# A change to a kernel

A Trainium2 kernel in Tile for eight cores. Each change is traced through the code before it is run; then its result is given, and at the end why.

## The inputs

From the reference program:

~~~python
kernel_name = 'mk_prb_d1_jaxref_r8_a50ee6'
~~~

The reference program's inputs, by name, type and shape, before any split over the cores:

~~~text
L0_attn_x: bfloat16 [4, 512, 128]
L0_attn_ln1_g: bfloat16 [128]
L0_attn_ln1_b: bfloat16 [128]
L0_attn_ln2_g: bfloat16 [128]
L0_attn_ln2_b: bfloat16 [128]
L0_attn_W_qkv: bfloat16 [128, 384]
L0_attn_W_O: bfloat16 [128, 128]
L0_attn_b_O: bfloat16 [128]
L0_attn_W_ug: bfloat16 [128, 256]
L0_attn_b_ug: bfloat16 [256]
L0_attn_B_w: bfloat16 [128, 128]
L0_attn_A: bfloat16 [128]
L0_attn_C_w: bfloat16 [128, 128]
L0_attn_mlp_W1: bfloat16 [128, 512]
L0_attn_mlp_b1: bfloat16 [512]
L0_attn_mlp_W2: bfloat16 [512, 128]
L0_attn_mlp_b2: bfloat16 [128]
L0_ffn_router_ln_w: bfloat16 [128]
L0_ffn_router_ln_b: bfloat16 [128]
L0_ffn_router_w: bfloat16 [128, 8]
L0_ffn_router_b: bfloat16 [8]
L0_ffn_exp_ln_w: bfloat16 [8, 128]
L0_ffn_exp_ln_b: bfloat16 [8, 128]
L0_ffn_w1: bfloat16 [8, 128, 512]
L0_ffn_b1: bfloat16 [8, 512]
L0_ffn_w2: bfloat16 [8, 512, 128]
L0_ffn_b2: bfloat16 [8, 128]
L0_ffn_out_ln_w: bfloat16 [128]
L0_ffn_out_ln_b: bfloat16 [128]
~~~

## The kernel

This version passes the check below.

~~~python
import numpy as np
import ml_dtypes
import concourse.bass as bass
from concourse import mybir
A = mybir.ActivationFunctionType
ALU = mybir.AluOpType
AX = mybir.AxisListType
BF = mybir.dt.bfloat16
F32 = mybir.dt.float32
U32 = mybir.dt.uint32
ET = mybir.EngineType
EPS = 1e-5
NEG = -1.0e30
def input_shard_spec():
    return {"L0_attn_x": (("core_a", "core_b"), None, None)}
def _tables():
    c = np.arange(128)
    ident = np.eye(128, dtype=np.float32)
    qsel = (c[:, None] % 32 == c[None, :] % 32).astype(np.float32)
    hmask = ((c[:, None] // 8) % 4 == np.arange(4)[None, :]).astype(np.float32)
    iota = np.tile(np.arange(8, dtype=np.float32)[None, :], (128, 1))
    j = np.arange(512)
    sel = -(c[:, None] % 32 == 2 * (j[None, :] // 128) + (j[None, :] % 128) // 64).astype(np.float32)
    cst = np.concatenate([qsel, hmask, iota], axis=1)
    q = c[:, None] % 32
    kk = np.arange(64)[None, :]
    band = (kk > q) & (kk <= q + 32)
    m = np.where(band, 0.0, NEG).astype(np.float32)
    m0 = np.where(band & (kk >= 32), 0.0, NEG).astype(np.float32)
    dyn = np.zeros((2, 128, 1026), np.float32)
    for h in range(2):
        for b in range(8):
            dyn[h, :, b * 64:(b + 1) * 64] = m0 if (h == 0 and b == 0) else m
        dyn[h, :, 512] = float(h)
        dyn[h, 0:32, 514:1026] = dyn[h, 0:32, 0:512]
        dyn[h, 32:64, 514:1026] = sel[0:32]
    bf = ml_dtypes.bfloat16
    return ident.astype(bf), cst.astype(bf), dyn.astype(bf)
def kernel(tc, ins, outs):
    nc = tc.nc
    I = {k.replace("L0_", ""): v for k, v in ins.items()}
    out = outs[0]
    id_np, cst_np, dyn_np = _tables()
    id_d = nc.inline_tensor(id_np, name="id_tab")
    cst_d = nc.inline_tensor(cst_np, name="cst_tab")
    dyn_d = nc.inline_tensor(dyn_np, name="dyn_tab")
    PE, ACT, DVE, POOL, SP = nc.tensor, nc.scalar, nc.vector, nc.gpsimd, nc.sync
    with tc.sbuf_pool(name="sb", bufs=1) as sb, tc.psum_pool(name="ps", bufs=1) as ps, \
            tc.manual_schedule(engines={ET.PE, ET.Activation, ET.DVE, ET.Pool, ET.SP}):
        def T(shape, dt, name):
            return sb.tile(shape, dt, name=name)
        def bank(tag, bufs, shape=(128, 512), dt=F32, name=None):
            return ps.tile(list(shape), dt, tag=tag, bufs=bufs, name=name or tag)
        def vrow(k):
            return I[k].rearrange("(a d) -> a d", a=1)
        pid = SP.partition_id()
        half = pid % 2
        x0 = I["attn_x"][0]
        x_t = T([128, 4, 128], BF, "x_t")
        ident = T([128, 128], BF, "ident")
        rows1 = T([128, 128], BF, "rows1")
        rowsB = T([128, 128], BF, "rowsB")
        rowsC = T([128, 128], BF, "rowsC")
        b1r = T([128, 512], BF, "b1r")
        mb1r = T([128, 512], BF, "mb1r")
        epst = T([128, 6], F32, "epst")
        mx = [T([128, 32], BF, f"mx{g}") for g in range(4)]
        rq = [T([64, 128], BF, f"rq{g}") for g in range(4)]
        wide = T([128, 512], BF, "wide")
        cst = T([128, 140], BF, "cst")
        DVE.memset(wide[:], 0.0)
        DVE.memset(rows1[:], 0.0)
        DVE.memset(rowsB[:], 0.0)
        DVE.memset(epst[:, 0:1], EPS)
        DVE.memset(epst[:, 1:2], EPS * EPS)
        DVE.memset(epst[:, 2:4], -0.5)
        DVE.memset(epst[:, 4:5], float(np.log(2.0)))
        DVE.memset(rowsC[:], 0.0)
        DVE.memset(b1r[:], 0.0)
        DVE.memset(mb1r[:], 0.0)
        for g in range(4):
            DVE.memset(mx[g][:], 0.0)
        RB = dict(rlw=0, rlb=1, A=2, b_ug=3, ew=5, eb=13)
        RC = dict(ln2_g=0, ln2_b=1, b_O=2, mb2=3, rb=4)
        ACT.dma_start(out=x_t[:, 0:2, :], in_=x0[0:256, :].rearrange("(p a) d -> p a d", a=2))
        ACT.dma_start(out=ident[:], in_=id_d[:, :])
        ACT.dma_start(out=rows1[0:1, :], in_=vrow("attn_ln1_g"))
        ACT.preload_act_table_set("natural_log_exp_and_others")
        SP.dma_start(out=x_t[:, 2:4, :], in_=x0[bass.ds(half * 256, 256), :].rearrange("(p a) d -> p a d", a=2))
        SP.dma_start(out=rows1[1:2, :], in_=vrow("attn_ln1_b"))
        wqkv = T([128, 384], BF, "wqkv")
        SP.dma_start(out=wqkv[:], in_=I["attn_W_qkv"][:, :])
        SP.dma_start(out=cst[:], in_=cst_d[:, :])
        dyn = T([128, 1026], BF, "dyn")
        SP.dma_start(out=dyn[:], in_=dyn_d[bass.ds(half, 1), :, :].rearrange("a p f -> p (a f)"))
        POOL.dma_start(out=rowsB[0:1, :], in_=vrow("ffn_router_ln_w"))
        POOL.dma_start(out=rowsB[1:2, :], in_=vrow("ffn_router_ln_b"))
        POOL.dma_start(out=rowsB[5:13, :], in_=I["ffn_exp_ln_w"][:, :])
        POOL.dma_start(out=rowsB[13:21, :], in_=I["ffn_exp_ln_b"][:, :])
        POOL.dma_start(out=rowsB[2:3, :], in_=vrow("attn_A"))
        POOL.dma_start(out=rowsB[3:5, :], in_=I["attn_b_ug"].rearrange("(a d) -> a d", d=128))
        wug = T([128, 256], BF, "wug")
        SP.dma_start(out=wug[:], in_=I["attn_W_ug"][:, :])
        bw = T([128, 128], BF, "bw")
        SP.dma_start(out=bw[:], in_=I["attn_B_w"][:, :])
        rw_b = T([128, 8], BF, "rw_b")
        SP.dma_start(out=rw_b[:], in_=I["ffn_router_w"][:, :])
        SP.dma_start(out=b1r[0:8, :], in_=I["ffn_b1"][:, :])
        w1 = T([128, 8, 512], BF, "w1")
        w2 = T([128, 8, 4, 128], BF, "w2")
        w1v = I["ffn_w1"].rearrange("e h i -> h e i")
        w2v = I["ffn_w2"].rearrange("e (p c) h -> p e c h", c=4)
        def ldw1(e):
            SP.dma_start(out=w1[:, e:e + 2, :], in_=w1v[:, e:e + 2, :])
        def ldw2(e):
            SP.dma_start(out=w2[:, e:e + 2], in_=w2v[:, e:e + 2])
        ldw1(0)
        SP.dma_start(out=rowsC[4:5, 0:8], in_=vrow("ffn_router_b"))
        wo = T([128, 128], BF, "wo")
        SP.dma_start(out=wo[:], in_=I["attn_W_O"][:, :])
        cwc = T([128, 2, 128], BF, "cwc")
        SP.dma_start(out=cwc[:, 0, :], in_=I["attn_C_w"][:, :])
        SP.dma_start(out=rowsC[2:3, :], in_=vrow("attn_b_O"))
        ldw1(2)
        SP.dma_start(out=rowsC[0:1, :], in_=vrow("attn_ln2_g"))
        SP.dma_start(out=rowsC[1:2, :], in_=vrow("attn_ln2_b"))
        SP.dma_start(out=rowsC[3:4, :], in_=vrow("attn_mlp_b2"))
        ldw2(0)
        b2t = T([8, 128], BF, "b2t")
        SP.dma_start(out=b2t[:], in_=I["ffn_b2"][:, :])
        ldw1(4)
        SP.dma_start(out=mb1r[0:1, :], in_=vrow("attn_mlp_b1"))
        mw1 = T([128, 512], BF, "mw1")
        SP.dma_start(out=mw1[:], in_=I["attn_mlp_W1"][:, :])
        ldw2(2)
        mw2 = T([128, 4, 128], BF, "mw2")
        SP.dma_start(out=mw2[:], in_=I["attn_mlp_W2"].rearrange("(p c) h -> p c h", c=4))
        ldw1(6)
        ldw2(4)
        ldw2(6)
        owb = T([128, 2, 128], BF, "owb")
        SP.dma_start(out=owb[:, 0, :], in_=vrow("ffn_out_ln_w").to_broadcast([128, 128]))
        SP.dma_start(out=owb[:, 1, :], in_=vrow("ffn_out_ln_b").to_broadcast([128, 128]))
        va = T([128, 4, 16, 2, 9], BF, "va")
        st = T([128, 4, 6], F32, "st")
        mv = T([128, 4, 2], F32, "mv")
        rA = T([128, 4], F32, "rA")
        r1 = T([128, 2], F32, "r1")
        xhf = T([128, 2, 128], F32, "xhf")
        xhb = T([128, 2, 128], BF, "xhb")
        identf = T([128, 128], F32, "identf")
        POOL.tensor_copy(identf[:], ident[:])
        POOL.memset(va[:], 0.0)
        POOL.memset(va[0:64, :, :, 0, 8], 1.0)
        POOL.memset(va[64:128, :, :, 1, 8], 1.0)
        cf = T([128, 12], F32, "cf")
        POOL.tensor_copy(cf[:], cst[:, 128:140])
        hmask, iota = cf[:, 0:4], cf[:, 4:12]
        qsel = cst[:, 0:128]
        wdr = T([128, 128], BF, "wdr")
        rwf = T([128, 8], F32, "rwf")
        flag = T([128, 1], F32, "flag")
        def stats(h):
            for t in (2 * h, 2 * h + 1):
                DVE.bn_stats(st[:, t, :], x_t[:, t, :])
            for t in (2 * h, 2 * h + 1):
                DVE.bn_aggr(mv[:, t, :], st[:, t, :])
            lnv = T([128, 2], F32, f"lnv{h}")
            ACT.activation(lnv[:], mv[:, 2 * h:2 * h + 2, 1], A.Ln, scale=1.0 + EPS, bias=epst[:, 1:2])
            ACT.activation(rA[:, 2 * h:2 * h + 2], lnv[:], A.Exp, scale=-0.5)
        stats(0)
        stats(1)
        for t in (1, 0):
            DVE.tensor_scalar(xhb[:, t, :], x_t[:, t, :], mv[:, t, 0:1], rA[:, t:t + 1], op0=ALU.subtract, op1=ALU.mult)
        Sg = [bank("a", 4, (128, 512), F32, f"S{g}") for g in range(4)]
        for _ in range(9):
            PE.matmul(Sg[3][:], wide[:, 0:128], wide[:], start=True, stop=True)
        colp = bank("m", 2, (128, 128), BF, "colp")
        PE.transpose(colp[:], rows1[:], ident[:])
        cols1 = T([128, 2], F32, "cols1")
        xTp = bank("h", 2, (128, 2, 128), BF, "xTp")
        for t in (1, 0):
            PE.transpose(xTp[:, t, :], xhb[:, t, :], ident[:])
        xTo = bank("h", 2, (128, 2, 128), F32, "xTo")
        DVE.tensor_copy(cols1[:], colp[:, 0:2])
        for t in range(2):
            DVE.tensor_scalar(xhf[:, t, :], x_t[:, 2 + t, :], mv[:, 2 + t, 0:1], rA[:, 2 + t:3 + t], op0=ALU.subtract, op1=ALU.mult)
            PE.transpose(xTo[:, t, :], xhf[:, t, :], identf[:])
        xa = T([128, 512], BF, "xa")
        nat = lambda ap: ap.rearrange("p (q a) -> p a q", a=2)
        ACT.activation(nat(xa[:, 0:256]), xTp[:], A.Identity, scale=cols1[:, 0:1], bias=cols1[:, 1:2])
        DVE.tensor_scalar(nat(xa[:, 256:512]), xTo[:], cols1[:, 0:1], cols1[:, 1:2], op0=ALU.mult, op1=ALU.add)
        xhT = T([128, 256], BF, "xhT")
        ACT.copy(xhT[:], xTo[:].rearrange("p a q -> p (a q)"))
        for _ in range(2):
            PE.matmul(Sg[3][:], wide[:, 0:128], wide[:], start=True, stop=True)
        for g in range(4):
            POOL.tensor_copy(rq[g][0:32, :], qsel[0:32, :])
        POOL.tensor_tensor(wdr[:], bw[:], wug[:, 0:128], op=ALU.add)
        POOL.tensor_copy(flag[:], dyn[:, 512:513])
        POOL.tensor_copy(rwf[:], rw_b[:])
        def dummy(t, n):
            o = t[:].rearrange("p a b -> p (a b)") if len(t.shape) == 3 else t[:]
            for _ in range(n):
                PE.matmul(o, wide[:, 0:128], wide[:], start=True, stop=True)
        def col(name, j=0):
            return cols[:, RB[name] + j:RB[name] + j + 1]
        ib = lambda r: ident[:, r:r + 1].to_broadcast([128, 128])
        qp = bank("m", 2, (128, 256), F32, "qp")
        PE.matmul(qp[:], wqkv[:, 0:128], xa[:, 256:512], start=True, stop=True)
        kp = bank("m", 2, (128, 288), F32, "kp")
        PE.matmul(kp[:], wqkv[:, 128:256], xa[:, 224:512], start=True, stop=True)
        qeA = T([128, 4, 4, 32], BF, "qeA")
        qeB = T([128, 4, 4, 32], BF, "qeB")
        qv = qp[:].rearrange("p (b q) -> p b q", q=32)
        kT = T([128, 288], BF, "kT")
        for h4 in range(4):
            ACT.mul(qeA[:, :, h4, :], qv[:, 0:4], hmask[:, h4:h4 + 1])
        DVE.tensor_tensor(qeB[:], qv[:, 4:8].unsqueeze(2).to_broadcast([128, 4, 4, 32]), hmask.unsqueeze(1).unsqueeze(3).to_broadcast([128, 4, 4, 32]), op=ALU.mult)
        DVE.tensor_copy(kT[:], kp[:])
        def qe(gs, b):
            t = qeA if b < 4 else qeB
            return t[gs, b % 4, :, :].rearrange("p h q -> p (h q)")
        vp = bank("h", 2, (128, 4, 128), F32, "vp")
        for b in range(8):
            c0 = (b % 2) * 64
            PE.matmul(vp[c0:c0 + 64, b // 2, :], xa[:, 224 + 32 * b:288 + 32 * b], wqkv[:, 256:384], start=True, stop=True, tile_position=(0, c0))
        dummy(Sg[3], 2)
        for g in range(4):
            gs = slice(32 * g, 32 * g + 32)
            PE.matmul(Sg[g][:], qsel[gs, :], dyn[gs, 0:512], start=True, stop=False, tile_position=(32 * g, 0))
        for b in range(8):
            for g in range(4):
                gs = slice(32 * g, 32 * g + 32)
                PE.matmul(Sg[g][:, b * 64:(b + 1) * 64], qe(gs, b), kT[gs, b * 32:b * 32 + 64], start=False, stop=(b == 7), tile_position=(32 * g, 0))
        for i in range(2):
            rs = slice(64 * i, 64 * i + 64)
            ACT.copy(va[rs, :, :, i, 0:8], vp[rs, :, :].rearrange("p b (h d) -> p b h d", d=8))
        xes, hes = {}, {}
        def prep(e):
            xe = sb.tile([128, 256], BF, tag="xe", bufs=8, name=f"xe{e}")
            POOL.tensor_scalar(xe[:], xhT[:], col("ew", e), col("eb", e), op0=ALU.mult, op1=ALU.add)
            hes[e] = sb.tile([128, 4, 256], BF, tag="he", bufs=8, name=f"he{e}")
            xes[e] = xe
        def up(e, j, hp=None):
            if hp is None:
                hp = bank("h", 2, (128, 2, 256), F32, "hp")
            on_act = (2 * e + j) % 8 in (1, 3, 5, 6, 7)
            for c in range(2):
                cc = 2 * j + c
                if not on_act:
                    PE.matmul(hp[:, c, :], b1r[:, cc::4], ident[:, e:e + 1].to_broadcast([128, 256]), start=True, stop=False)
                PE.matmul(hp[:, c, :], w1[:, e, cc::4], xes[e][:], start=on_act, stop=True)
            if on_act:
                for c in range(2):
                    cc = 2 * j + c
                    ACT.activation(hes[e][:, cc, :], hp[:, c, :], A.Gelu, bias=b1c[:, cc, e:e + 1])
            else:
                ACT.activation(hes[e][:, 2 * j:2 * j + 2, :], hp[:], A.Gelu)
        pT = T([128, 4, 4, 128], BF, "pT")
        Tg, mxps = [], []
        def st_a(g):
            gs = slice(32 * g, 32 * g + 32)
            Tg.append(bank("a", 4, (128, 4, 128), F32, f"ST{g}"))
            for b in range(8):
                c0 = (b % 2) * 64
                PE.matmul(Tg[g][c0:c0 + 64, b // 2, :], kT[gs, b * 32:b * 32 + 64], qe(gs, b), start=(b < 2), stop=False, tile_position=(32 * g, c0))
            mxp = bank("m", 2, (128, 128), F32, f"mxp{g}")
            PE.matmul(mxp[32:64, :], mx[g][:], ident[:], start=True, stop=True, tile_position=(0, 32))
            ACT.copy(rq[g][32:64, :], mxp[32:64, :])
        def st_b(g):
            for p in range(4):
                PE.matmul(Tg[g][:, p, :], dyn[0:64, 514 + p * 128:642 + p * 128], rq[g][:], start=False, stop=(p == 3), tile_position=(0, 0))
            ACT.activation(pT[:, g, :, :], Tg[g][:], A.Exp, scale=float(8 ** -0.5))
        ovs = []
        def pv(g):
            if not ovs:
                ovs.append(bank("a", 4, (128, 16, 2, 9), F32, "ov"))
            for h4 in range(4):
                for p in range(4):
                    h = 4 * g + h4
                    PE.matmul(ovs[0][32 * p:32 * p + 32, h], pT[:, g, p, h4 * 32:h4 * 32 + 32], va[:, p, h], start=True, stop=True, tile_position=(0, 32 * p))
        for g in range(4):
            DVE.tensor_reduce(mx[g][:, 0:8], Sg[g][:].rearrange("p (b k) -> p b k", k=64), axis=AX.X, op=ALU.max)
            if g == 0:
                colBp = bank("h", 2, (128, 128), BF, "colBp")
                PE.transpose(colBp[:], rowsB[:], ident[:])
                cols = T([128, 21], F32, "cols")
                DVE.tensor_copy(cols[:], colBp[:, 0:21])
                dp = bank("m", 2, (128, 512), F32, "dp")
                PE.matmul(dp[:], wdr[:], xa[:], start=True, stop=True)
                dr = T([128, 512], F32, "dr")
                ACT.activation(dr[:], dp[:], A.Identity, bias=col("b_ug"))
                hp00 = bank("h", 2, (128, 2, 256), F32, "hp00")
                prep(0)
            if g == 1:
                xr = T([128, 256], F32, "xr")
                DVE.tensor_scalar(xr[:], xTo[:].rearrange("p a q -> p (a q)"), col("rlw"), col("rlb"), op0=ALU.mult, op1=ALU.add)
                prep(1)
            st_a(g)
            dummy(hp00, 1)
            if g:
                st_b(g - 1)
        sT0 = T([128, 256], F32, "sT0")
        s0 = T([128, 1], F32, "s0")
        sT = T([128, 256], BF, "sT")
        DVE.tensor_tensor_scan(sT0[:], col("A").to_broadcast([128, 256]), dr[:, 0:256], 0.0, op0=ALU.mult, op1=ALU.add)
        DVE.tensor_scalar(s0[:], sT0[:, 255:256], flag[:], None, op0=ALU.mult)
        DVE.tensor_tensor_scan(sT[:], col("A").to_broadcast([128, 256]), dr[:, 256:512], s0[:], op0=ALU.mult, op1=ALU.add)
        POOL.tensor_scalar(cwc[:, 1, :], cwc[:, 0, :], -1.0, None, op0=ALU.mult)
        up(0, 0, hp00)
        pv(0)
        st_b(3)
        pv(1)
        pv(2)
        lnv1 = T([128, 2], F32, "lnv1")
        ACT.activation(lnv1[:], mv[:, 2:4, 1], A.Ln, scale=1.0, bias=epst[:, 0:1])
        ACT.activation(r1[:], lnv1[:], A.Exp, scale=-0.5, bias=epst[:, 4:5])
        ACT.preload_act_table_set("gelu_and_others")
        gp = bank("m", 2, (128, 2, 128), F32, "gp")
        for t in range(2):
            PE.matmul(gp[:, t, :], xa[:, 256 + t:512:2], wug[:, 128:256], start=True, stop=False)
            PE.matmul(gp[:, t, :], ib(RB["b_ug"] + 1), rowsB[:], start=False, stop=True)
        th = T([128, 2, 128], F32, "th")
        ACT.activation(th[:], gp[:], A.Tanh, scale=0.5)
        pv(3)
        b1p = bank("m", 2, (128, 4, 8), F32, "b1p")
        for c in range(4):
            PE.matmul(b1p[:, c, :], b1r[:, c::4], ident[:, 0:8], start=True, stop=True)
        b1c = T([128, 4, 8], F32, "b1c")
        lp = bank("m", 2, (128, 2, 8), F32, "lp")
        for t in range(2):
            PE.matmul(lp[:, t, :], xr[:, t * 128:(t + 1) * 128], rwf[:], start=True, stop=False)
            PE.matmul(lp[:, t, :], ib(RC["rb"]), rowsC[:, 0:8], start=False, stop=True)
        xn2 = T([128, 2, 128], BF, "xn2")
        for t in range(2):
            DVE.tensor_scalar(xn2[:, t, :], x_t[:, 2 + t, :], mv[:, 2 + t, 0:1], r1[:, t:t + 1], op0=ALU.subtract, op1=ALU.mult)
        DVE.tensor_copy(b1c[:], b1p[:])
        ov = ovs[0]
        rec = T([128, 16, 2], F32, "rec")
        DVE.reciprocal(rec[:], ov[:, :, :, 8])
        ob = T([128, 2, 128], BF, "ob")
        pm = [bank("a", 4, (128, 2, 128), F32, f"pm{t}") for t in range(2)]
        for t in range(2):
            PE.matmul(pm[t][:].rearrange("p a d -> p (a d)"), sT[:, t::2], cwc[:].rearrange("p a d -> p (a d)"), start=True, stop=False)
            PE.matmul(pm[t][:], ib(RC["b_O"]), rowsC[:].unsqueeze(1).to_broadcast([128, 2, 128]), start=False, stop=False)
            PE.matmul(pm[t][:, 0, :], ident[:], xn2[:, t, :], start=False, stop=False)
        oTp = bank("m", 2, (128, 256), BF, "oTp")
        for t in range(2):
            DVE.tensor_tensor(ob[:, t, :].rearrange("p (h d) -> p h d", d=8), ov[:, :, t, 0:8], rec[:, :, t].unsqueeze(2).to_broadcast([128, 16, 8]), op=ALU.mult)
            PE.transpose(oTp[:, t * 128:(t + 1) * 128], ob[:, t, :], ident[:])
        oT = T([128, 256], BF, "oT")
        DVE.tensor_copy(oT[:].rearrange("p (c b q) -> p b c q", b=2, q=32), oTp[:].rearrange("p (b c q) -> p b c q", b=2, q=32))
        up(0, 1)
        for t in range(2):
            PE.matmul(pm[t][:], oT[:, t::2], wo[:].unsqueeze(1).to_broadcast([128, 2, 128]), start=False, stop=True)
        for e in range(2, 8):
            prep(e)
        up(1, 0)
        x1 = T([128, 2, 128], F32, "x1")
        st2 = T([128, 2, 6], F32, "st2")
        mv2 = T([128, 2, 2], F32, "mv2")
        rr2 = T([128, 2], F32, "rr2")
        for t in range(2):
            DVE.tensor_tensor(x1[:, t, :], pm[t][:, 1, :], th[:, t, :], op=ALU.mult)
            DVE.tensor_tensor(x1[:, t, :], pm[t][:, 0, :], x1[:, t, :], op=ALU.add)
            DVE.bn_stats(st2[:, t, :], x1[:, t, :])
            DVE.bn_aggr(mv2[:, t, :], st2[:, t, :])
            DVE.tensor_scalar(rr2[:, t:t + 1], mv2[:, t, 1:2], 4.0 * EPS, None, op0=ALU.add)
            POOL.tensor_tensor(rr2[:, t:t + 1], rr2[:, t:t + 1], epst[:, 2:3], op=ALU.pow)
        colCp = bank("m", 2, (128, 128), BF, "colCp")
        PE.transpose(colCp[:], rowsC[:], ident[:])
        colC = T([128, 2], F32, "colC")
        DVE.tensor_copy(colC[:], colCp[:, 0:2])
        lg = T([128, 2, 8], F32, "lg")
        DVE.tensor_copy(lg[:], lp[:])
        up(1, 1)
        up(2, 0)
        hb = T([128, 2, 128], BF, "hb")
        hTp = bank("m", 2, (128, 256), BF, "hTp")
        for t in range(2):
            DVE.tensor_scalar(hb[:, t, :], x1[:, t, :], mv2[:, t, 0:1], rr2[:, t:t + 1], op0=ALU.subtract, op1=ALU.mult)
            PE.transpose(hTp[:, t * 128:(t + 1) * 128], hb[:, t, :], ident[:])
        up(2, 1)
        hT = T([128, 256], BF, "hT")
        DVE.tensor_scalar(hT[:], hTp[:], colC[:, 0:1], colC[:, 1:2], op0=ALU.mult, op1=ALU.add)
        m8 = T([128, 2, 8], F32, "m8")
        i8 = T([128, 2, 8], U32, "i8")
        for t in range(2):
            DVE.max(m8[:, t, :], lg[:, t, :])
        for t in range(2):
            DVE.max_index(i8[:, t, :], m8[:, t, :], lg[:, t, :])
        dm = T([128, 2], F32, "dm")
        DVE.tensor_tensor(dm[:], m8[:, :, 0], m8[:, :, 1], op=ALU.subtract)
        idf = T([128, 2, 2], F32, "idf")
        DVE.tensor_copy(idf[:], i8[:, :, 0:2])
        tg = T([128, 2], F32, "tg")
        ACT.activation(tg[:], dm[:], A.Tanh, scale=0.5)
        up(3, 0)
        gw = T([128, 2, 2], F32, "gw")
        DVE.tensor_scalar(gw[:, :, 0], tg[:], 0.5, 0.5, op0=ALU.mult, op1=ALU.add)
        DVE.tensor_scalar(gw[:, :, 1], tg[:], -0.5, 0.5, op0=ALU.mult, op1=ALU.add)
        oh = T([128, 2, 2, 8], F32, "oh")
        gate = T([128, 2, 8], F32, "gate")
        for t in range(2):
            for k in range(2):
                DVE.tensor_scalar(oh[:, t, k, :], iota, idf[:, t, k:k + 1], gw[:, t, k:k + 1], op0=ALU.is_equal, op1=ALU.mult)
        DVE.tensor_tensor(gate[:], oh[:, :, 0, :], oh[:, :, 1, :], op=ALU.add)
        gateb = T([128, 2, 8], BF, "gateb")
        DVE.tensor_copy(gateb[:], gate[:])
        mh = T([128, 4, 256], BF, "mh")
        def mlp_up(j):
            hp = bank("h", 2, (128, 2, 256), F32, "mhp")
            for c in range(2):
                cc = 2 * j + c
                PE.matmul(hp[:, c, :], mb1r[:, cc::4], ident[:, 0:1].to_broadcast([128, 256]), start=True, stop=False)
                PE.matmul(hp[:, c, :], mw1[:, cc::4], hT[:], start=False, stop=True)
            ACT.activation(mh[:, 2 * j:2 * j + 2, :], hp[:], A.Gelu)
        acc = T([128, 2, 128], F32, "acc")
        def down(e):
            eo = bank("m", 2, (128, 2, 128), F32, "eo")
            for t in range(2):
                for c in range(4):
                    PE.matmul(eo[:, t, :], hes[e][:, c, t * 128:(t + 1) * 128], w2[:, e, c, :], start=(c == 0), stop=(c == 3))
            for t in range(2):
                DVE.scalar_tensor_tensor(acc[:, t, :], eo[:, t, :], gate[:, t, e:e + 1], acc[:, t, :], op0=ALU.mult, op1=ALU.add)
        mlp_up(0)
        gTp = bank("m", 2, (8, 256), BF, "gTp")
        for t in range(2):
            PE.transpose(gTp[:, t * 128:(t + 1) * 128], gateb[:, t, :], ident[:])
        gT = T([8, 256], BF, "gT")
        DVE.tensor_copy(gT[:], gTp[:])
        mlp_up(1)
        bp = bank("m", 2, (128, 2, 128), F32, "bp")
        for t in range(2):
            PE.matmul(bp[:, t, :], gT[:, t * 128:(t + 1) * 128], b2t[:], start=True, stop=True)
        DVE.tensor_copy(acc[:], bp[:])
        up(3, 1)
        down(0)
        up(4, 0)
        mo = bank("a", 4, (128, 2, 128), F32, "mo")
        for t in range(2):
            for c in range(4):
                PE.matmul(mo[:, t, :], mh[:, c, t * 128:(t + 1) * 128], mw2[:, c, :], start=(c == 0), stop=False)
            PE.matmul(mo[:, t, :], ib(RC["mb2"]), rowsC[:], start=False, stop=True)
        up(4, 1)
        xx1 = T([128, 2, 128], F32, "xx1")
        s3 = T([128, 2, 128], F32, "s3")
        xob = T([128, 2, 128], F32, "xob")
        obf = owb[:, 1, :].unsqueeze(1).to_broadcast([128, 2, 128])
        POOL.tensor_tensor(xob[:], x_t[:, 2:4, :], obf, op=ALU.add)
        DVE.scalar_tensor_tensor(xx1[:], x1[:], 0.5, xob[:], op0=ALU.mult, op1=ALU.add)
        DVE.tensor_tensor(s3[:], mo[:], xx1[:], op=ALU.add)
        up(5, 0)
        down(1)
        up(5, 1)
        down(2)
        up(6, 0)
        down(3)
        up(6, 1)
        down(4)
        up(7, 0)
        down(5)
        up(7, 1)
        down(6)
        down(7)
        st3 = T([128, 2, 6], F32, "st3")
        mv3 = T([128, 2, 2], F32, "mv3")
        rr3 = T([128, 2], F32, "rr3")
        f = T([128, 2, 128], F32, "f")
        fin = T([128, 2, 128], BF, "fin")
        for t in range(2):
            DVE.bn_stats(st3[:, t, :], acc[:, t, :])
            DVE.bn_aggr(mv3[:, t, :], st3[:, t, :])
            DVE.tensor_scalar(rr3[:, t:t + 1], mv3[:, t, 1:2], EPS, None, op0=ALU.add)
            POOL.tensor_tensor(rr3[:, t:t + 1], rr3[:, t:t + 1], epst[:, 2:3], op=ALU.pow)
        for t in range(2):
            DVE.scalar_tensor_tensor(f[:, t, :], acc[:, t, :], mv3[:, t, 0:1], owb[:, 0, :], op0=ALU.subtract, op1=ALU.mult)
        for t in range(2):
            DVE.scalar_tensor_tensor(fin[:, t, :], f[:, t, :], rr3[:, t:t + 1], s3[:, t, :], op0=ALU.mult, op1=ALU.add)
        every = T([128, 8, 256], BF, "every")
        with tc.collective(replica_groups=[list(range(8))], shared_outs=[every[:]], sems=1) as cc:
            (recv,) = cc.sems
            inc = cc.remote_dma_broadcast_einops(every[:], fin[:].rearrange("p a d -> p (a d)"), remote_sem=recv, repeat="R p f -> S p R f")
            cc.wait_inc(recv, inc, acquire=[every[:]])
        ov_ = out.rearrange("b (h p a) d -> p (b h) (a d)", h=2, a=2)
        SP.dma_start(out=ov_[:, 0:4], in_=every[:, 0:4])
        ACT.dma_start(out=ov_[:, 4:8], in_=every[:, 4:8])
~~~

## The check

Each version is built for the chip and then run in the instruction-level simulator with its race detector on. The run must end, and the outputs must be finite and agree with the reference within bounds. A version can fail by a data race, a semaphore race, a deadlock, NaN or inf, wrong values, a read of memory that it has not written, or a refusal by the build. The simulator fills memory that was never written with NaN and refuses most reads of bytes that still belong to an earlier tile. Tile gives a tile its slot at its first write; tiles of one tag take their slots in the order in which the code first writes them, while other ready work may be reordered; a deadlock over slots is found when the kernel is built.

## Change 1, to the kernel above

~~~diff
--- before.py
+++ after.py
@@ -151,10 +151,10 @@
         identf = T([128, 128], F32, "identf")
         POOL.tensor_copy(identf[:], ident[:])
         POOL.memset(va[:], 0.0)
+        cf = T([128, 12], F32, "cf")
+        POOL.tensor_copy(cf[:], cst[:, 128:140])
         POOL.memset(va[0:64, :, :, 0, 8], 1.0)
         POOL.memset(va[64:128, :, :, 1, 8], 1.0)
-        cf = T([128, 12], F32, "cf")
-        POOL.tensor_copy(cf[:], cst[:, 128:140])
         hmask, iota = cf[:, 0:4], cf[:, 4:12]
         qsel = cst[:, 0:128]
         wdr = T([128, 128], BF, "wdr")
@@ -186,12 +186,15 @@
         for t in range(2):
             DVE.tensor_scalar(xhf[:, t, :], x_t[:, 2 + t, :], mv[:, 2 + t, 0:1], rA[:, 2 + t:3 + t], op0=ALU.subtract, op1=ALU.mult)
             PE.transpose(xTo[:, t, :], xhf[:, t, :], identf[:])
+        colBp = bank("m", 2, (128, 128), BF, "colBp")
+        PE.transpose(colBp[:], rowsB[:], ident[:])
+        cols = T([128, 21], F32, "cols")
+        DVE.tensor_copy(cols[:], colBp[:, 0:21])
         xa = T([128, 512], BF, "xa")
         nat = lambda ap: ap.rearrange("p (q a) -> p a q", a=2)
         ACT.activation(nat(xa[:, 0:256]), xTp[:], A.Identity, scale=cols1[:, 0:1], bias=cols1[:, 1:2])
         DVE.tensor_scalar(nat(xa[:, 256:512]), xTo[:], cols1[:, 0:1], cols1[:, 1:2], op0=ALU.mult, op1=ALU.add)
         xhT = T([128, 256], BF, "xhT")
-        ACT.copy(xhT[:], xTo[:].rearrange("p a q -> p (a q)"))
         for _ in range(2):
             PE.matmul(Sg[3][:], wide[:, 0:128], wide[:], start=True, stop=True)
         for g in range(4):
@@ -206,26 +209,22 @@
         def col(name, j=0):
             return cols[:, RB[name] + j:RB[name] + j + 1]
         ib = lambda r: ident[:, r:r + 1].to_broadcast([128, 128])
-        qp = bank("m", 2, (128, 256), F32, "qp")
-        PE.matmul(qp[:], wqkv[:, 0:128], xa[:, 256:512], start=True, stop=True)
-        kp = bank("m", 2, (128, 288), F32, "kp")
+        qps = [bank("m", 2, (128, 4, 32), F32, f"qp{i}") for i in range(2)]
+        for i in range(2):
+            PE.matmul(qps[i][:].rearrange("p b q -> p (b q)"), wqkv[:, 0:128], xa[:, 256 + 128 * i:384 + 128 * i], start=True, stop=True)
+        kp = bank("h", 2, (128, 288), F32, "kp")
         PE.matmul(kp[:], wqkv[:, 128:256], xa[:, 224:512], start=True, stop=True)
         qeA = T([128, 4, 4, 32], BF, "qeA")
         qeB = T([128, 4, 4, 32], BF, "qeB")
-        qv = qp[:].rearrange("p (b q) -> p b q", q=32)
         kT = T([128, 288], BF, "kT")
         for h4 in range(4):
-            ACT.mul(qeA[:, :, h4, :], qv[:, 0:4], hmask[:, h4:h4 + 1])
-        DVE.tensor_tensor(qeB[:], qv[:, 4:8].unsqueeze(2).to_broadcast([128, 4, 4, 32]), hmask.unsqueeze(1).unsqueeze(3).to_broadcast([128, 4, 4, 32]), op=ALU.mult)
+            ACT.mul(qeA[:, :, h4, :], qps[0][:], hmask[:, h4:h4 + 1])
+        DVE.tensor_tensor(qeB[:], qps[1][:].unsqueeze(2).to_broadcast([128, 4, 4, 32]), hmask.unsqueeze(1).unsqueeze(3).to_broadcast([128, 4, 4, 32]), op=ALU.mult)
         DVE.tensor_copy(kT[:], kp[:])
         def qe(gs, b):
             t = qeA if b < 4 else qeB
             return t[gs, b % 4, :, :].rearrange("p h q -> p (h q)")
-        vp = bank("h", 2, (128, 4, 128), F32, "vp")
-        for b in range(8):
-            c0 = (b % 2) * 64
-            PE.matmul(vp[c0:c0 + 64, b // 2, :], xa[:, 224 + 32 * b:288 + 32 * b], wqkv[:, 256:384], start=True, stop=True, tile_position=(0, c0))
-        dummy(Sg[3], 2)
+        dummy(Sg[3], 3)
         for g in range(4):
             gs = slice(32 * g, 32 * g + 32)
             PE.matmul(Sg[g][:], qsel[gs, :], dyn[gs, 0:512], start=True, stop=False, tile_position=(32 * g, 0))
@@ -233,7 +232,18 @@
             for g in range(4):
                 gs = slice(32 * g, 32 * g + 32)
                 PE.matmul(Sg[g][:, b * 64:(b + 1) * 64], qe(gs, b), kT[gs, b * 32:b * 32 + 64], start=False, stop=(b == 7), tile_position=(32 * g, 0))
-        for i in range(2):
+        ACT.copy(xhT[:], xTo[:].rearrange("p a q -> p (a q)"))
+        xr = T([128, 256], F32, "xr")
+        ACT.activation(xr[:], xTo[:].rearrange("p a q -> p (a q)"), A.Identity, scale=col("rlw"), bias=col("rlb"))
+        dp = bank("m", 2, (128, 512), F32, "dp")
+        PE.matmul(dp[:], wdr[:], xa[:], start=True, stop=True)
+        dr = T([128, 512], F32, "dr")
+        ACT.activation(dr[:], dp[:], A.Identity, bias=col("b_ug"))
+        vp = bank("h", 2, (128, 4, 128), F32, "vp")
+        for b in range(8):
+            c0 = (b % 2) * 64
+            PE.matmul(vp[c0:c0 + 64, b // 2, :], xa[:, 224 + 32 * b:288 + 32 * b], wqkv[:, 256:384], start=True, stop=True, tile_position=(0, c0))
+        def va_copy(i):
             rs = slice(64 * i, 64 * i + 64)
             ACT.copy(va[rs, :, :, i, 0:8], vp[rs, :, :].rearrange("p b (h d) -> p b h d", d=8))
         xes, hes = {}, {}
@@ -242,21 +252,30 @@
             POOL.tensor_scalar(xe[:], xhT[:], col("ew", e), col("eb", e), op0=ALU.mult, op1=ALU.add)
             hes[e] = sb.tile([128, 4, 256], BF, tag="he", bufs=8, name=f"he{e}")
             xes[e] = xe
-        def up(e, j, hp=None):
+        hps = {}
+        def on_act(e, j):
+            return (2 * e + j) % 8 in (1, 3, 5, 6, 7)
+        def up_pe(e, j, hp=None):
             if hp is None:
                 hp = bank("h", 2, (128, 2, 256), F32, "hp")
-            on_act = (2 * e + j) % 8 in (1, 3, 5, 6, 7)
+            hps[e, j] = hp
+            oa = on_act(e, j)
             for c in range(2):
                 cc = 2 * j + c
-                if not on_act:
+                if not oa:
                     PE.matmul(hp[:, c, :], b1r[:, cc::4], ident[:, e:e + 1].to_broadcast([128, 256]), start=True, stop=False)
-                PE.matmul(hp[:, c, :], w1[:, e, cc::4], xes[e][:], start=on_act, stop=True)
-            if on_act:
+                PE.matmul(hp[:, c, :], w1[:, e, cc::4], xes[e][:], start=oa, stop=True)
+        def up_act(e, j):
+            hp = hps[e, j]
+            if on_act(e, j):
                 for c in range(2):
                     cc = 2 * j + c
                     ACT.activation(hes[e][:, cc, :], hp[:, c, :], A.Gelu, bias=b1c[:, cc, e:e + 1])
             else:
                 ACT.activation(hes[e][:, 2 * j:2 * j + 2, :], hp[:], A.Gelu)
+        def up(e, j):
+            up_pe(e, j)
+            up_act(e, j)
         pT = T([128, 4, 4, 128], BF, "pT")
         Tg, mxps = [], []
         def st_a(g):
@@ -280,62 +299,85 @@
                 for p in range(4):
                     h = 4 * g + h4
                     PE.matmul(ovs[0][32 * p:32 * p + 32, h], pT[:, g, p, h4 * 32:h4 * 32 + 32], va[:, p, h], start=True, stop=True, tile_position=(0, 32 * p))
+        lnv1 = T([128, 2], F32, "lnv1")
+        ACT.activation(lnv1[:], mv[:, 2:4, 1], A.Ln, scale=1.0, bias=epst[:, 0:1])
+        ACT.activation(r1[:], lnv1[:], A.Exp, scale=-0.5, bias=epst[:, 4:5])
+        va_copy(0)
         for g in range(4):
             DVE.tensor_reduce(mx[g][:, 0:8], Sg[g][:].rearrange("p (b k) -> p b k", k=64), axis=AX.X, op=ALU.max)
-            if g == 0:
-                colBp = bank("h", 2, (128, 128), BF, "colBp")
-                PE.transpose(colBp[:], rowsB[:], ident[:])
-                cols = T([128, 21], F32, "cols")
-                DVE.tensor_copy(cols[:], colBp[:, 0:21])
-                dp = bank("m", 2, (128, 512), F32, "dp")
-                PE.matmul(dp[:], wdr[:], xa[:], start=True, stop=True)
-                dr = T([128, 512], F32, "dr")
-                ACT.activation(dr[:], dp[:], A.Identity, bias=col("b_ug"))
-                hp00 = bank("h", 2, (128, 2, 256), F32, "hp00")
-                prep(0)
-            if g == 1:
-                xr = T([128, 256], F32, "xr")
-                DVE.tensor_scalar(xr[:], xTo[:].rearrange("p a q -> p (a q)"), col("rlw"), col("rlb"), op0=ALU.mult, op1=ALU.add)
-                prep(1)
-            st_a(g)
-            dummy(hp00, 1)
-            if g:
-                st_b(g - 1)
+        for e in range(3):
+            prep(e)
+        POOL.tensor_scalar(cwc[:, 1, :], cwc[:, 0, :], -1.0, None, op0=ALU.mult)
+        prep(3)
+        st_a(0)
+        va_copy(1)
+        st_a(1)
+        st_b(0)
+        st_a(2)
+        st_b(1)
+        hp00 = bank("h", 2, (128, 2, 256), F32, "hp00")
+        up_pe(0, 0, hp00)
+        st_a(3)
+        st_b(2)
+        pv(0)
+        st_b(3)
+        ACT.preload_act_table_set("gelu_and_others")
         sT0 = T([128, 256], F32, "sT0")
         s0 = T([128, 1], F32, "s0")
         sT = T([128, 256], BF, "sT")
         DVE.tensor_tensor_scan(sT0[:], col("A").to_broadcast([128, 256]), dr[:, 0:256], 0.0, op0=ALU.mult, op1=ALU.add)
         DVE.tensor_scalar(s0[:], sT0[:, 255:256], flag[:], None, op0=ALU.mult)
         DVE.tensor_tensor_scan(sT[:], col("A").to_broadcast([128, 256]), dr[:, 256:512], s0[:], op0=ALU.mult, op1=ALU.add)
-        POOL.tensor_scalar(cwc[:, 1, :], cwc[:, 0, :], -1.0, None, op0=ALU.mult)
-        up(0, 0, hp00)
-        pv(0)
-        st_b(3)
-        pv(1)
-        pv(2)
-        lnv1 = T([128, 2], F32, "lnv1")
-        ACT.activation(lnv1[:], mv[:, 2:4, 1], A.Ln, scale=1.0, bias=epst[:, 0:1])
-        ACT.activation(r1[:], lnv1[:], A.Exp, scale=-0.5, bias=epst[:, 4:5])
-        ACT.preload_act_table_set("gelu_and_others")
+        lp = bank("m", 2, (128, 2, 8), F32, "lp")
+        PE.matmul(lp[:], ib(RC["rb"]), rowsC[:, 0:8].unsqueeze(1).to_broadcast([128, 2, 8]), start=True, stop=False)
+        for t in range(2):
+            PE.matmul(lp[:, t, :], xr[:, t * 128:(t + 1) * 128], rwf[:], start=False, stop=(t == 1))
         gp = bank("m", 2, (128, 2, 128), F32, "gp")
         for t in range(2):
             PE.matmul(gp[:, t, :], xa[:, 256 + t:512:2], wug[:, 128:256], start=True, stop=False)
             PE.matmul(gp[:, t, :], ib(RB["b_ug"] + 1), rowsB[:], start=False, stop=True)
         th = T([128, 2, 128], F32, "th")
-        ACT.activation(th[:], gp[:], A.Tanh, scale=0.5)
-        pv(3)
+        pv(1)
+        pv(2)
+        lg = T([128, 2, 8], F32, "lg")
+        DVE.tensor_copy(lg[:], lp[:])
         b1p = bank("m", 2, (128, 4, 8), F32, "b1p")
         for c in range(4):
             PE.matmul(b1p[:, c, :], b1r[:, c::4], ident[:, 0:8], start=True, stop=True)
         b1c = T([128, 4, 8], F32, "b1c")
-        lp = bank("m", 2, (128, 2, 8), F32, "lp")
-        for t in range(2):
-            PE.matmul(lp[:, t, :], xr[:, t * 128:(t + 1) * 128], rwf[:], start=True, stop=False)
-            PE.matmul(lp[:, t, :], ib(RC["rb"]), rowsC[:, 0:8], start=False, stop=True)
+        DVE.tensor_copy(b1c[:], b1p[:])
+        pv(3)
+        up_pe(0, 1)
+        m8 = T([128, 2, 8], F32, "m8")
+        i8 = T([128, 2, 8], U32, "i8")
+        for t in range(2):
+            DVE.max(m8[:, t, :], lg[:, t, :])
+        for t in range(2):
+            DVE.max_index(i8[:, t, :], m8[:, t, :], lg[:, t, :])
+        dm = T([128, 2], F32, "dm")
+        POOL.tensor_tensor(dm[:], m8[:, :, 0], m8[:, :, 1], op=ALU.subtract)
+        idf = T([128, 2, 2], F32, "idf")
+        POOL.tensor_copy(idf[:], i8[:, :, 0:2])
+        tg = T([128, 2], F32, "tg")
+        ACT.activation(th[:], gp[:], A.Tanh, scale=0.5)
+        ACT.activation(tg[:], dm[:], A.Tanh, scale=0.5)
+        up_act(0, 0)
+        up_act(0, 1)
+        gw = T([128, 2, 2], F32, "gw")
+        POOL.tensor_scalar(gw[:, :, 0], tg[:], 0.5, 0.5, op0=ALU.mult, op1=ALU.add)
+        POOL.tensor_scalar(gw[:, :, 1], tg[:], -0.5, 0.5, op0=ALU.mult, op1=ALU.add)
+        oh = T([128, 2, 2, 8], F32, "oh")
+        gate = T([128, 2, 8], F32, "gate")
+        for t in range(2):
+            for k in range(2):
+                POOL.tensor_scalar(oh[:, t, k, :], iota, idf[:, t, k:k + 1], gw[:, t, k:k + 1], op0=ALU.is_equal, op1=ALU.mult)
+        POOL.tensor_tensor(gate[:], oh[:, :, 0, :], oh[:, :, 1, :], op=ALU.add)
+        gateb = T([128, 2, 8], BF, "gateb")
+        POOL.tensor_copy(gateb[:], gate[:])
+        prep(4)
         xn2 = T([128, 2, 128], BF, "xn2")
         for t in range(2):
             DVE.tensor_scalar(xn2[:, t, :], x_t[:, 2 + t, :], mv[:, 2 + t, 0:1], r1[:, t:t + 1], op0=ALU.subtract, op1=ALU.mult)
-        DVE.tensor_copy(b1c[:], b1p[:])
         ov = ovs[0]
         rec = T([128, 16, 2], F32, "rec")
         DVE.reciprocal(rec[:], ov[:, :, :, 8])
@@ -351,11 +393,8 @@
             PE.transpose(oTp[:, t * 128:(t + 1) * 128], ob[:, t, :], ident[:])
         oT = T([128, 256], BF, "oT")
         DVE.tensor_copy(oT[:].rearrange("p (c b q) -> p b c q", b=2, q=32), oTp[:].rearrange("p (b c q) -> p b c q", b=2, q=32))
-        up(0, 1)
         for t in range(2):
             PE.matmul(pm[t][:], oT[:, t::2], wo[:].unsqueeze(1).to_broadcast([128, 2, 128]), start=False, stop=True)
-        for e in range(2, 8):
-            prep(e)
         up(1, 0)
         x1 = T([128, 2, 128], F32, "x1")
         st2 = T([128, 2, 6], F32, "st2")
@@ -372,8 +411,8 @@
         PE.transpose(colCp[:], rowsC[:], ident[:])
         colC = T([128, 2], F32, "colC")
         DVE.tensor_copy(colC[:], colCp[:, 0:2])
-        lg = T([128, 2, 8], F32, "lg")
-        DVE.tensor_copy(lg[:], lp[:])
+        for e in range(5, 8):
+            prep(e)
         up(1, 1)
         up(2, 0)
         hb = T([128, 2, 128], BF, "hb")
@@ -384,30 +423,7 @@
         up(2, 1)
         hT = T([128, 256], BF, "hT")
         DVE.tensor_scalar(hT[:], hTp[:], colC[:, 0:1], colC[:, 1:2], op0=ALU.mult, op1=ALU.add)
-        m8 = T([128, 2, 8], F32, "m8")
-        i8 = T([128, 2, 8], U32, "i8")
-        for t in range(2):
-            DVE.max(m8[:, t, :], lg[:, t, :])
-        for t in range(2):
-            DVE.max_index(i8[:, t, :], m8[:, t, :], lg[:, t, :])
-        dm = T([128, 2], F32, "dm")
-        DVE.tensor_tensor(dm[:], m8[:, :, 0], m8[:, :, 1], op=ALU.subtract)
-        idf = T([128, 2, 2], F32, "idf")
-        DVE.tensor_copy(idf[:], i8[:, :, 0:2])
-        tg = T([128, 2], F32, "tg")
-        ACT.activation(tg[:], dm[:], A.Tanh, scale=0.5)
         up(3, 0)
-        gw = T([128, 2, 2], F32, "gw")
-        DVE.tensor_scalar(gw[:, :, 0], tg[:], 0.5, 0.5, op0=ALU.mult, op1=ALU.add)
-        DVE.tensor_scalar(gw[:, :, 1], tg[:], -0.5, 0.5, op0=ALU.mult, op1=ALU.add)
-        oh = T([128, 2, 2, 8], F32, "oh")
-        gate = T([128, 2, 8], F32, "gate")
-        for t in range(2):
-            for k in range(2):
-                DVE.tensor_scalar(oh[:, t, k, :], iota, idf[:, t, k:k + 1], gw[:, t, k:k + 1], op0=ALU.is_equal, op1=ALU.mult)
-        DVE.tensor_tensor(gate[:], oh[:, :, 0, :], oh[:, :, 1, :], op=ALU.add)
-        gateb = T([128, 2, 8], BF, "gateb")
-        DVE.tensor_copy(gateb[:], gate[:])
         mh = T([128, 4, 256], BF, "mh")
         def mlp_up(j):
             hp = bank("h", 2, (128, 2, 256), F32, "mhp")
~~~

### Trace

1. The hunks in order.
 - `cf` moves ahead of two `va` memsets on POOL.
 - `colBp` moves from tag `h` to tag `m`, before `xa`, and `xhT` is copied later.
 - `qp` becomes `qps[0]` and `qps[1]` (tag `m`); `kp` moves to tag `h`; `vp` moves after the S matmuls.
 - `xr` goes from DVE to ACT; `dp`/`dr` are earlier; `va_copy` is split.
 - `up` is split into `up_pe` and `up_act`.
 - The softmax loop is unrolled, dummies into `hp00` are dropped, and `lnv1`/`r1` are earlier.
 - `lp` is rebuilt with the bias first. The top-2 and gate chain moves earlier, mostly to POOL, and the preps are spread.

2. Tag `m` has two slots, and all five engines sit under `manual_schedule`, so each queue follows code order. First writes: `colp`, `colBp`, `qp0`, `qp1`, `dp`, `mxp0`, `mxp1`, `mxp2`, `mxp3`, `lp`, `gp`, `b1p`, `oTp`, `colCp`, `hTp`, `gTp`, `bp`, then the eight `eo`. Does any release sit behind its own waiter?
 - `qp0` needs the `cols1` copy on DVE and `qp1` needs `DVE.tensor_copy(cols[:], colBp[:, 0:21])`; both precede the DVE write of `xa`.
 - `dp` needs the four `ACT.mul`. They read `qps[0]` and `hmask`, from POOL's `cf`.
 - `mxp0` needs the `qeB` product. `mxp1` needs `dr`, which is ahead of all `rq` copies on ACT. `mxp2` and `mxp3` need the copies of `rq[0]` and `rq[1]`.
 - `lp` needs the `rq[2]` copy and `gp` the `rq[3]` copy; both are before the last exponentials on ACT. `b1p` needs DVE's `lg`, fed by `lp`.
 - `oTp` needs `th` or `b1c`; ACT reaches `th` after the exp of g=3. `colCp` needs `b1c`; `hTp` needs `oT`.
 Every edge points backwards in code, so no cycle arises on this tag.

3. Tag `h`, up to hp(1,0): `xTp`, `xTo`, `kp`, `vp`, `hp00`, hp(0,1), hp(1,0). `kp` waits for ACT's first `xa` half. `vp` waits for `kT` or for the three readers of `xTo`: DVE's second half, `ACT.copy(xhT...)` and `ACT.activation(xr...)`. All three are coded above `vp`, and PE's `dp` needs none of `vp`. `hp00` needs whichever of these two `vp` did not take: `kT` or the three readers of `xTo`. hp(0,1) needs both `va_copy` calls, which precede it. hp(1,0) needs `up_act(0, 0)`. That sits behind `tg`, so the chain of step 6 must not need PE work after `up(1, 0)`.

4. Tag `a`: S0..S3, then ST0..ST3 on the same four slots, then `ov`, `pm0`, `pm1`, `mo`. ST0 waits for the reduce of S0; all four reduces precede `st_a(0)` and depend only on S matmuls. `ov` first appears in `pv(0)`, after `st_b(2)`, and needs the exp of g=0, issued in `st_b(0)`. `pm0` needs the exp of g=1 and `pm1` of g=2. The order is clean.

5. The attention unrolling: `st_a(g)` pairs with `st_b(g)` for g=0..3, each once. PE runs a0, a1, b0, a2, b1, up_pe(0,0), a3, b2, pv0, b3, with pv1, pv2 and pv3 later. Does `pv(0)` see a complete `va`? `va_copy(0)` and `va_copy(1)` are both traced before it. The columns at 8 come from POOL's memsets, still traced before any copy. `up_pe(0, 0, hp00)` reads `xes[0]`, made by `prep(0)` just before `st_a(0)`, and `prep` reads `xhT` and `cols`, both written earlier. Each is ready.

6. The routing chain. PE writes `lp`; DVE copies `lg`, then `b1c`, then `DVE.max` and `max_index`; POOL makes `dm` and `idf`; ACT makes `th`, `tg`; POOL makes `gw`, `oh`, `gate`, `gateb`. `b1c` needs `b1p`, which PE issues after `pv(2)`, itself needing the exp of g=2 on ACT, ahead of `th`. `pv(3)` needs the exp of g=3, also ahead. PE's `up(1, 0)` is not an input anywhere here. POOL waits on `tg` while holding back only `prep(4)`, the `rr2` pows and later preps, none of which `tg` needs. That settles the question left in step 3.

7. `lp` accumulation. The first matmul has `start=True` over `lp[:]`, 16 columns, with row 4 of `rowsC` through `ib(RC["rb"])`. Then t=0 and t=1 add with `start=False`, stop at t=1. Might the second pair overwrite? The Trainium skill's PSUM page states that a start clears the bits of the bank and sets those of its outputs, and that later matmuls add where bits are set. All 16 columns carry the bias bit, and no other start reaches this bank before `lg`. The sum equals the old one, apart from order. `rowsC` row 4 has its memset and its DMA traced above.

8. Query split: `xa[:, 256:384]` gives blocks 0..3 and `xa[:, 384:512]` blocks 4..7, viewed as `(128, 4, 32)`. `qe` uses `qeA` for b<4 and `qeB` otherwise with b % 4. At b=0, b=4 and b=7 this gives blocks 0, 4 and 7. The S bank seeds and K slices are unchanged, and three dummies into `Sg[3]` precede its restarting seed.

9. Operand legality on moved work. POOL touches `m8`, `i8`, `tg`, `iota`, `idf`, `gw`, `gate`, `xhT`, `cwc`: all SBUF, which respects the skill's rule that GpSimd cannot reach PSUM. `xr` on ACT reads PSUM with two `[128, 1]` pointers, as the affine allows. The POOL `is_equal`/`mult` with two fp32 pointer scalars is the only new kind of operand form; the Trainium skill does not say it is excluded. The uint32 indices 0..7 convert exactly, so `is_equal` against `iota` stays exact. POOL writes and reads remain in the same partitions, so the warning about stale bytes across Q7 cores does not apply.

10. Names and first reads. `b1c` is bound before `up_act(0, 1)`, the first call that uses it: (0,0) gives index 0, which is not in the set, and (0,1) gives 1, which is. `r1` is written earlier than `xn2` reads it. `cols` exists before `xr`, `dr` and `prep`. Preps cover 0..2, 3, 4 and 5..7, once each, before up(1..7) needs them; `xe` and `he` have eight slots. SBUF gains no sizeable tile.

11. Activation tables: `lnv1` and `r1` run before the gelu preload, as do all four exps. Both tanh calls and the gelus run after it; the moved `tg` joins `th` there. The bf16 `hT` path and `down` are untouched.

12. Weighing: no slot cycle, missing writer or changed arithmetic was found. The riskiest access is the write of `vp` over the slot of `kp` or `xTo`, closed by `kT`, `xr` and `xhT` being coded above it. The residual doubt is the POOL `is_equal` form. The forecast is a pass.

Verdict before the run: it passes the check (chance of passing: 84 in 100).

### Result

The version passed the check.

## Why change 1 passed

A near version read memory that it had not written, or went out of bounds:

~~~text
concourse.bass_interp.WorkerFailure: Worker process crashed during simulation: 1 (exit code 1), 2 (exit code 1), 3 (exit code 1), 4 (exit code 1), 5 (exit code 1), 6 (exit code 1), 7 (exit code 1), 8 (exit code 1)
Worker 1 raised RuntimeError: Attempt to read data for sbuf tensor b1c_503 (id: 75) accessed memory that's uninitialized
(The other workers' errors are in this exception's `raised`, and on stderr.)
~~~

From that version to this one:

~~~diff
--- before.py
+++ after.py
@@ -346,4 +346,5 @@
             PE.matmul(b1p[:, c, :], b1r[:, c::4], ident[:, 0:8], start=True, stop=True)
         b1c = T([128, 4, 8], F32, "b1c")
+        DVE.tensor_copy(b1c[:], b1p[:])
         pv(3)
         up_pe(0, 1)
@@ -378,5 +379,4 @@
         for t in range(2):
             DVE.tensor_scalar(xn2[:, t, :], x_t[:, 2 + t, :], mv[:, 2 + t, 0:1], r1[:, t:t + 1], op0=ALU.subtract, op1=ALU.mult)
-        DVE.tensor_copy(b1c[:], b1p[:])
         ov = ovs[0]
         rec = T([128, 16, 2], F32, "rec")
~~~

The place most easily broken is the bias tile `b1c`. The change moves its first reader up: `up_act(0, 1)` now stands before the `xn2` block, and for (0, 1) the index (2 * 0 + 1) % 8 = 1 is in the set, so `ACT.activation(..., bias=b1c[:, cc, e:e + 1])` reads it. The change therefore also moves `DVE.tensor_copy(b1c[:], b1p[:])` to just after `b1c = T([128, 4, 8], F32, "b1c")`, ahead of `pv(3)` and that read.

The near version differs in this line only: its copy stood after the `xn2` loop, below `up_act(0, 1)`. Tile takes dependencies from the order in which the code traces accesses, so the activation there had no earlier writer to wait for. The message names the tile: "sbuf tensor b1c_503 (id: 75) accessed memory that's uninitialized". In the kernel before the change the late copy was harmless, because `up(0, 1)` came later still, after `oT`.

The rule, that a read must follow its writer in traced order, comes from Tile's access tracking; the message shows its breach.

The copy's new place also closes no slot cycle: `b1p` needs PE work up to `pv(2)`, whose exponentials ACT issues before `th`.

The trace in hindsight. The forecast was right. Step 10 comes nearest to the point: it finds that `up_act(0, 1)` is the first call that uses `b1c` and computes index 1. It says only that `b1c` "is bound before" the call; the binding is not the protection, since the near version binds it there too. The written copy is placed correctly in step 6, "DVE copies `lg`, then `b1c`".

Step 3 counts three readers of `xTo`; recounted, there are three, all above `vp`, so it stands. Step 9 is false where it calls the POOL `is_equal`/`mult` with two fp32 pointer scalars "the only new kind of operand form": `prep` already gave `POOL.tensor_scalar` two fp32 columns of `cols`, so the operand form is old. What is new on POOL there includes the `is_equal` operation and the uint32 source `i8` of `idf`. Step 6 is incomplete where it says that POOL's wait on `tg` holds back "only" `prep(4)`, the `rr2` pows and later preps: `xob` and the `rr3` pows also follow on that queue. None of them feeds `tg`, so its conclusion holds.

The pass settles in the simulator the doubt in step 9 about the POOL `is_equal` form; no run on a chip is shown.

To carry over. When a split moves a consumer earlier, check that the write of every operand, here a bias tile, is traced before it; the tile's allocation line is not enough.
